# A change to a kernel

A Trainium2 kernel in raw Bass. Each change is traced through the code before it is run; then its result is given, and at the end why.

## The inputs

From the reference program:

~~~python
kernel_name = 'mk_gnn_preln_d4_gnn_r32_be0a08'
~~~

The reference program's inputs, by name, type and shape:

~~~text
x: float32 [3125, 128]
src: int32 [103125]
dst: int32 [103125]
edge_attr_64: float32 [103125, 64]
edge_type_16: int32 [103125]
edge_weight1: float32 [103125, 1]
node_type_8: int32 [3125]
node_vec1: float32 [3125, 1]
L0_gnn_msg_W1: float32 [256, 128]
L0_gnn_msg_b1: float32 [128]
L0_gnn_msg_W2: float32 [128, 128]
L0_gnn_msg_b2: float32 [128]
L0_gnn_upd_W1: float32 [256, 128]
L0_gnn_upd_b1: float32 [128]
L0_gnn_upd_W2: float32 [128, 128]
L0_gnn_upd_b2: float32 [128]
L0_gnn_att_W1: float32 [256, 128]
L0_gnn_att_b1: float32 [128]
L0_gnn_att_W2: float32 [128, 1]
L0_gnn_att_b2: float32 [1]
L0_gnn_glb_W: float32 [128, 128]
L0_gnn_glb_b: float32 [128]
L1_gnn_eps: float32 []
L1_gnn_W1: float32 [128, 128]
L1_gnn_b1: float32 [128]
L1_gnn_gamma: float32 [128]
L1_gnn_beta: float32 [128]
L1_gnn_W2: float32 [128, 128]
L1_gnn_b2: float32 [128]
L2_gnn_type_emb: float32 [8, 128]
L2_gnn_Wk: float32 [256, 128]
L2_gnn_Wq: float32 [256, 128]
L2_gnn_Wv: float32 [256, 128]
L2_gnn_rel_scale: float32 [16, 8]
L2_gnn_Wo: float32 [128, 128]
L2_gnn_bo: float32 [128]
L2_gnn_Wskip: float32 [256, 128]
L2_gnn_gamma: float32 [128]
L2_gnn_beta: float32 [128]
L3_gnn_Wq: float32 [128, 128]
L3_gnn_bq: float32 [128]
L3_gnn_Wk: float32 [128, 128]
L3_gnn_bk: float32 [128]
L3_gnn_Wv: float32 [128, 128]
L3_gnn_bv: float32 [128]
L3_gnn_We: float32 [64, 8]
L3_gnn_be: float32 [8]
L3_gnn_Wc1: float32 [1, 32]
L3_gnn_bc1: float32 [32]
L3_gnn_Wc2: float32 [32, 8]
L3_gnn_bc2: float32 [8]
L3_gnn_Wd1: float32 [1, 16]
L3_gnn_bd1: float32 [16]
L3_gnn_Wd2: float32 [16, 8]
L3_gnn_bd2: float32 [8]
L3_gnn_Wo: float32 [128, 128]
L3_gnn_bo: float32 [128]
L3_gnn_gamma: float32 [128]
L3_gnn_beta: float32 [128]
~~~

## The kernel

This version passes the check below. Parts that the changes do not touch are left out, as marked.

~~~python
import numpy as np
import concourse.bass as bass
from concourse import mybir
from contextlib import ExitStack
f32 = mybir.dt.float32
i32 = mybir.dt.int32
bf16 = mybir.dt.bfloat16
ALU = mybir.AluOpType
ACT = mybir.ActivationFunctionType
AX = mybir.AxisListType
P = 128
N = 3125
E = 103125
F = 128
NB = -(-N // P)
# ... lines 16 to 23 left out
ds = bass.ds
# ... lines 25 to 37 left out
    def sem(self, name):
        self.sems.append(self.nc.alloc_semaphore(name=name))
        return self.sems[-1]
# ... lines 41 to 55 left out
    k["before"] = top.sb("before", [P, P])
# ... lines 57 to 144 left out
class EdgeTerms:
# ... lines 146 to 190 left out
        for to, source in jobs:
# ... lines 192 to 227 left out
    def begin_vector(self, dve):
        nc = self.nc
        dve.sem_inc(self.hots, 2)
# ... lines 231 to 241 left out
    def begin_tensor(self, pe):
        pe.sem_inc(self.turned, 2)
        pe.sem_inc(self.done, 2)
# ... lines 245 to 263 left out
    def begin_scalar(self, act):
        act.sem_inc(self.moved, 2)
        act.sem_inc(self.hidden, 2)
# ... lines 267 to 278 left out
def sort_edges(nc, k, key_col, lo_col, keys, rec, chunk_block, ps, scratch, tag, a, ends, loads):
# ... lines 280 to 283 left out
    with ExitStack() as ctx:
# ... lines 285 to 293 left out
        with ExitStack() as ctx2:
# ... lines 295 to 350 left out
            def _(pe):
                for j in range(2):
                    pe.sem_inc(used[j], 1)
# ... lines 354 to 429 left out
        with ExitStack() as ctx2:
            s = Core(nc, ctx2)
            SLOTS = 4
# ... lines 433 to 437 left out
            run = s.sb("run" + tag, [P, 2, G, NB])
            junk = s.sb("junk" + tag, [P, 2, G, P])
            found = s.sb("found" + tag, [P, 2, G, NB + 2])
# ... lines 441 to 443 left out
            pos = s.sb("pos" + tag, [P, SLOTS, G], i32)
# ... lines 445 to 450 left out
            admitted = s.sem("admitted" + tag)
            sent = [[s.sem(f"sent{j}{g}" + tag) for g in range(G)] for j in range(SLOTS)]
# ... lines 453 to 477 left out
            def _(dve):
                dve.sem_inc(used, 2)
                dve.sem_inc(chosen, 2)
                nc.vector.memset(found[:, :, :, NB + 1], WHOLE)
                def ahead(i, j, n):
# ... lines 483 to 490 left out
                    for g in range(n):
                        last = nc.vector.scalar_tensor_tensor(junk[:, b, g, :], krow[:, b, g, :], key_col[:, ds(at + g, 1)], k["before"][:, :],
                                                              ALU.is_equal, ALU.mult, accum_out=found[:, b, g, NB:NB + 1])
                    last.then_inc(used, 1)
                    terms.hot_types(dve, i, j, n == G)
                def positions(i, j, n, again):
                    b = j % 2
                    if n < G:
                        nc.vector.tensor_scalar(found[:, b, 0:n, NB + 1], pad_col[:, NC - n:NC], WHOLE, None, ALU.add)
                    dve.wait_ge(looked, i * 4 + (j + 1))
                    nc.vector.tensor_tensor(found[:, b, 0:n, 0:NB], ps[:, 2 + b, 0:n * NB].rearrange("p (g t) -> p g t", g=n), hot_hi[:, b, 0:n, :], ALU.mult).then_inc(chosen, 1)
                    dve.wait_ge(chosen, i * 4 + (j + 3))
                    nc.vector.tensor_reduce(slot[:, b, 0:n], found[:, b, 0:n, :], AX.X, ALU.add).then_inc(summed, 1)
# ... lines 504 to 506 left out
                    if again:
                        for g in range(n):
                            dve.wait_ge(sent[j][g], i * 16)
                    dve.wait_ge(split, i * 8 + (2 * j + 2))
                    nc.vector.scalar_tensor_tensor(pos[:, j, 0:n], place[:, b, 0:n], NV + 1 - 1.0 / P, share[:, b, 0:n], ALU.mult, ALU.add).then_inc(placed, 1)
# ... lines 512 to 524 left out
            def _(pe):
                pe.sem_inc(added, 2)
# ... lines 527 to 531 left out
                def step(i, j, n, after):
# ... lines 533 to 543 left out
                    for g in range(n):
                        done = nc.tensor.matmul(ps[:, 2 + b, g * NB:(g + 1) * NB], hot_lo_t[:, b, g, :], run[:, b, g, :],
# ... lines 546 to 555 left out
                        step(i, j, G, (i, j + 1) if j + 1 < SLOTS else (i + 1, 0))
                step(QUADS, 0, G, (QUADS, 1, False))
                step(QUADS, 1, tail, None)
            @block.scalar
            def _(act):
                act.sem_inc(kept, 2)
                def step(i, j, n, after, again):
                    b = j % 2
                    act.wait_ge(counted, i * 4 + (j + 1))
                    nc.scalar.activation(run[:, b, 0:n, :].rearrange("p g t -> p (g t)"), ps[:, 0, 0:n * NB], ACT.Copy).then_inc(copied, 1)
                    if after is not None:
                        terms.fill(act, *after)
                    if again:
                        for g in range(n):
                            act.wait_ge(sent[j][g], i * 16)
                    nc.scalar.activation(out[:, j, 0:n, 0:2], keys[:, ds(i * CH + j * G, n), :], ACT.Copy).then_inc(named, 1)
                    act.wait_ge(terms.done, i * 4 + (j + 3))
                    nc.scalar.activation(out[:, j, 0:n, 2:W_REC], ps[:, 4 + b, 0:n * 3 * H].rearrange("p (g w) -> p g w", g=n), ACT.Copy).then_inc(kept, 1)
                terms.begin_scalar(act)
                terms.fill(act, 0, 0)
                for j in range(SLOTS):
                    step(0, j, G, (0, j + 1) if j + 1 < SLOTS else (1, 0), False)
                with act.Fori(1, QUADS) as i:
                    for j in range(SLOTS):
                        step(i, j, G, (i, j + 1) if j + 1 < SLOTS else (i + 1, 0), True)
                step(QUADS, 0, G, (QUADS, 1, False), True)
                step(QUADS, 1, tail, None, True)
            @block.gpsimd
            def _(pool):
                def step(i, j, n):
                    pool.wait_ge(placed, i * 4 + (j + 1))
                    pool.wait_ge(named, i * 4 + (j + 1))
# ... lines 588 to 595 stand in the diff
                step(QUADS, 0, G)
                step(QUADS, 1, tail)
                for j in range(SLOTS):
                    for g in range(G):
                        pool.wait_ge(sent[j][g], 16 * (QUADS + (j == 0 or (j == 1 and g < tail))))
def sorted_index(nc, k, w, rec, g, a, ps):
    NT = -(-NV // P)
    T = 8
    W = rec.shape[1]
    with ExitStack() as ctx:
        c = Core(nc, ctx)
        r = c.sb("rec_in", [P, NV + 1, W])
        turned_sb = c.sb("loc_t", [P, NT, P], bf16)
        turned_src = c.sb("src_t", [P, NT, P])
        kind = c.sb("node_kind", [T, NP], i32)
        shared = c.sb("kind_hot_then_hidden", [HIDC, NP])
        kind_hot, hid = shared[0:T, :], shared
        row = c.sb("vec_row", [1, NP])
        tet = c.sb("tet_first", [P, NP])
        blk = c.sb("blk_f", [1, NV])
        first = c.sb("first_of", [P, NT])
        ids = r[:, :, :].rearrange("p v w -> p (v w)")[:, 0:NT * P].rearrange("p (t n) -> p t n", t=NT)
        lead = c.sb("lead_id", [1, 1])
        loaded, split, turned, moved, stored = c.sem("rec_loaded"), c.sem("rec_split"), c.sem("loc_turned"), c.sem("loc_moved"), c.sem("loc_stored")
        padded, kind_in, vec_in = c.sem("node_padded"), c.sem("kind_loaded"), c.sem("vec_loaded")
        hotted, tet_made, tet_kept = c.sem("kind_hot"), c.sem("tet_made"), c.sem("tet_kept")
        tet_stored = c.sem("tet_stored")
        vec_made, vec_kept, cons_out, cons_biased = c.sem("vec_made"), c.sem("vec_kept"), c.sem("cons_out"), c.sem("cons_biased")
        scaled, led, based, made, ids_stored = c.sem("blk_scaled"), c.sem("ids_led"), c.sem("ids_based"), c.sem("ids_made"), c.sem("ids_stored")
        block = ctx.enter_context(nc.Block())
        full = NV // P
# ... lines 627 to 939 left out
U = 8
# ... lines 941 to 950 left out
def attention_messages(nc, k, w, g, table, ht, ps, tag):
    with ExitStack() as ctx:
# ... lines 953 to 965 left out
        admitted, passed = c.sem("adm" + tag), c.sem("passed" + tag)
        gathered = [[c.sem(f"gat{j}{q}" + tag) for q in range(U)] for j in range(RING)]
        rows_in = [c.sem(f"rin{j}" + tag) for j in range(2)]
        hots = c.sem("hots" + tag)
        spread = c.sem("spread" + tag)
        summed, cut, dotted = c.sem("summed" + tag), c.sem("cut" + tag), c.sem("dotted" + tag)
        gated, weighted, added = c.sem("gated" + tag), c.sem("weighted" + tag), c.sem("added" + tag)
        block = ctx.enter_context(nc.Block())
        CH = RING * U
        PR = U // 2
        @block.sync
        def _(sp):
            for j in range(RING):
                sp.dma_start(idx[:, j, :], g["src"][:, j * U:(j + 1) * U]).then_inc(indexed[j], 16)
            with sp.Fori(0, LOOPS) as i:
                for j in range(RING):
                    sp.wait_ge(hots, i * RING + (j + 1))
                    sp.dma_start(rows[:, j % 2, :], g["loc_row"][ds((i * CH + j * U) * P, U * P)].rearrange("(o n) -> o n", o=1)
                                 .to_broadcast([P, U * P])).then_inc(rows_in[j % 2], 16)
                    for q in range(U):
                        sp.wait_ge(gathered[j][q], i * 16 + 16)
                    sp.sem_inc(passed, 1)
                    sp.dma_start(idx[:, j, :], g["src"][:, ds(i * CH + (CH + j * U), U)]).then_inc(indexed[j], 16)
            for j in range(RING):
                sp.wait_ge(indexed[j], 16 * (LOOPS + 1))
        @block.gpsimd
        def _(pool):
            with pool.Fori(0, LOOPS) as i:
                for j in range(RING):
                    pool.wait_ge(indexed[j], i * 16 + 16)
                    for q in range(U):
                        if q % 2 == 0:
# ... lines 998 to 1005 stand in the diff
            dve.sem_inc(dotted, CH)
            for t in range(NB):
                dve.wait_ge(row_made, t + 1)
                nc.vector.tensor_tensor(here[:, t, :], ps[:, t % 7, 0:2 * F], w["bias0"][:, :], ALU.add).then_inc(row_kept, 1)
            def hot_nodes(i, j):
                dve.wait_ge(rows_in[j % 2], i * (RING // 2 * 16) + (j // 2 * 16 + 16))
                dve.wait_ge(spread, i * (RING * PR) + (j * PR))
                for at in range(0, U * P, 2 * P):
                    last = nc.vector.tensor_scalar(hot_t[:, j % 2, at:at + 2 * P], rows[:, j % 2, at:at + 2 * P], k["part"][:, 0:1], None, ALU.is_equal)
                last.then_inc(hots, 1)
            def dot_att(i, j, m):
                dve.wait_ge(summed, i * (RING * PR) + (j * PR + m + 1))
                if m == 0:
                    dve.wait_ge(gated, i * RING + (j + 1))
                for q in (2 * m, 2 * m + 1):
                    nc.vector.scalar_tensor_tensor(prod[:, j % 2, q, :], there[:, j, q, F:2 * F], 0.0, w["att_w2"][:, :],
                                                   ALU.max, ALU.mult, accum_out=dot[:, j % 2, q:q + 1]).then_inc(dotted, 1)
            def weigh(i, j, m):
                if m == 0:
                    dve.wait_ge(gated, i * RING + (j + 3))
                    dve.wait_ge(added, i * CH + (j * U + U))
                for q in (2 * m, 2 * m + 1):
                    nc.vector.tensor_scalar(hot_s[:, j % 2, q, :], k["iota"][:, :], g["loc"][:, ds(i * CH + (j * U + q), 1)],
                                            att[:, j % 2, q:q + 1], ALU.is_equal, ALU.mult).then_inc(weighted, 1)
            def combine(i, j, before, after):
                for m in range(PR):
                    if before is not None:
                        weigh(*before, m)
                    for q in (2 * m, 2 * m + 1):
                        dve.wait_ge(gathered[j][q], i * 16 + 16)
                    dve.wait_ge(spread, i * (RING * PR) + (2 * PR + j * PR + m + 1))
# ... lines 1037 to 1056 left out
        def _(act):
            act.sem_inc(cut, RING * PR)
            act.sem_inc(gated, 2)
# ... lines 1060 to 1068 left out
        def _(pe):
            pe.sem_inc(spread, 2 * PR)
            pe.sem_inc(added, 2 * U)
# ... lines 1072 to 1111 left out
def collect(nc, k, ps, acc_t, sums, n_sums, tag, scale=None):
    with ExitStack() as ctx:
# ... lines 1114 to 1118 left out
        def _(dve):
            if n_sums:
                nc.vector.tensor_copy(sums[:, :], wide(ps)[:, NP:NP + n_sums]).then_inc(out, 1)
            else:
                dve.sem_inc(out, 1)
# ... lines 1124 to 1170 left out
class PlaceChunks:
    def __init__(self, nc, k, c, order):
# ... lines 1173 to 1189 left out
        self.sent = c.sem("chunks_sent")
# ... lines 1191 to 1199 left out
        for row, to in ((self.g["src_row"], self.rows[:, :, 0:P]), (self.g["loc_row"], self.near[:, :, :])):
# ... lines 1201 to 1236 left out
    def send(self, pool):
# ... lines 1238 to 1240 left out
        for t in range(TILES1):
            self.nc.gpsimd.indirect_dma_start(self.order.table, bass.IndirectOffsetOnAxis(self.place[:, t:t + 1], 0),
                                              self.rows[:, t, :], None).then_inc(self.sent, 16)
        pool.wait_ge(self.sent, 16 * TILES1)
# ... lines 1245 to 1265 left out
        which, first, count = self.part(n)
# ... lines 1267 to 1273 left out
        which, first, count = self.part(n)
        to = (self.order.src, self.order.loc)[which]
# ... lines 1276 to 1402 left out
TABLES = 4
# ... lines 1404 to 1407 left out
def neighbour_adds(nc, k, order, rows, sums, dense, ps, tag):
    with ExitStack() as ctx:
# ... lines 1410 to 1434 left out
        admitted = c.sem("admitted" + tag)
        sent = [c.sem(f"sent{t}" + tag) for t in range(TABLES)]
# ... lines 1437 to 1453 left out
        def _(dve):
# ... lines 1455 to 1476 left out
            def place(i, h, first):
                dve.wait_ge(shifted, half(i, h, 1) + 1)
                if not first:
                    for t in range(TABLES):
                        dve.wait_ge(sent[t], half(i, h, 16 * QUADS) - 16 * QUADS)
# ... lines 1482 to 1527 left out
        def _(act):
# ... lines 1529 to 1542 left out
            def take(i, h, q, first):
                act.wait_ge(summed, quad(i, h, q + 1))
                if not first:
                    for t in range(TABLES):
                        act.wait_ge(sent[t], i * (32 * QUADS) + 16 * (h * QUADS + q - 2 * QUADS + 1))
# ... lines 1548 to 1646 left out
        def _(pool):
# ... lines 1648 to 1652 left out
            def step(i, h, first):
                pool.wait_ge(placed, half(i, h, 1) + 1)
                for q in range(QUADS):
                    pool.wait_ge(made, quad(i, h, q + 1))
                    for t in range(TABLES):
                        if not (first and h == 0 and q == 0):
                            pool.wait_ge(sent[t], i * (32 * QUADS) + 16 * (h * QUADS + q))
                        pool.sem_inc(admitted, 1)
                        nc.gpsimd.indirect_dma_start(sums[t], bass.IndirectOffsetOnAxis(idx[:, h, 4 * q + t:4 * q + t + 1], 0),
                                                     out[:, h, 4 * q + t, :], None, compute_op=ALU.add).then_inc(sent[t], 16)
# ... lines 1663 to 1667 left out
            for t in range(TABLES):
                pool.wait_ge(sent[t], 32 * QUADS * GROUPS)
# ... lines 1670 to 1778 left out
def edge_products(nc, k, g, table, wide_row, here, width, got, spool, ps, tag, terms=None):
    with ExitStack() as ctx:
# ... lines 1781 to 1787 left out
        indexed, admitted, hots, spread = c.sem("indexed" + tag), c.sem("adm" + tag), c.sem("hots" + tag), c.sem("spread" + tag)
        multiplied, summed = c.sem("multiplied" + tag), c.sem("headed" + tag)
        gathered = [[c.sem(f"gat{j}{q}" + tag) for q in range(U)] for j in range(2)]
# ... lines 1791 to 1809 left out
        def _(act):
            if spool is not None:
                with act.Fori(0, ITERS) as i:
                    for j in range(2):
                        for q in range(U):
                            act.wait_ge(gathered[j][q], i * 16 + 16)
                        act.dma_start(spool[:, ds(i * CH + j * U, U), :], there[:, j, :, F:wide_row]).then_inc(spooled[j], 16)
# ... lines 1817 to 1819 left out
        def _(pool):
            def gather(i, j, again):
                pool.wait_ge(indexed, i * 2 + (j + 1))
                if again and spool is not None:
                    pool.wait_ge(spooled[j], i * 16)
                for q in range(U):
                    if q % 2 == 0:
                        pool.wait_ge(multiplied, i * (2 * PR) + (j * PR + q // 2 + 1))
                        pool.sem_inc(admitted, 1)
                    nc.gpsimd.indirect_dma_start(there[:, j, q, :], None, table,
                                                 bass.IndirectOffsetOnAxis(idx[:, j, q:q + 1], 0)).then_inc(gathered[j][q], 16)
# ... lines 1831 to 1836 left out
        def _(dve):
            dve.sem_inc(hots, 2)
            dve.sem_inc(multiplied, 2 * PR)
# ... lines 1840 to 1845 left out
            def combine(i, j):
# ... lines 1847 to 1851 left out
                for m in range(PR):
                    for q in (2 * m, 2 * m + 1):
                        dve.wait_ge(gathered[j][q], i * 16 + 16)
# ... lines 1855 to 1874 left out
        def _(pe):
            pe.sem_inc(spread, 2 * PR)
# ... lines 1877 to 1892 left out
def hgt_pass(nc, k, g, table, query, rec, low, ps):
    tag = "2"
    GROUPS = RING * LOOPS
    with ExitStack() as ctx:
# ... lines 1897 to 1910 left out
        found = c.sb("found_most" + tag, [P, 2])
# ... lines 1912 to 1917 left out
        admitted, landed, hots, spread = c.sem("adm" + tag), c.sem("landed" + tag), c.sem("hots" + tag), c.sem("spread" + tag)
# ... lines 1919 to 1923 left out
        gathered = [[c.sem(f"fetched{j}_{q}_" + tag) for q in range(U)] for j in range(RING)]
        indexed = [c.sem(f"indexed{j}" + tag) for j in range(RING)]
        rows_in = [c.sem(f"rin{j}" + tag) for j in range(2)]
        rel_in = [c.sem(f"rel_in{j}" + tag) for j in range(2)]
        block = ctx.enter_context(nc.Block())
        CH = RING * U
        HALF = U // 2
        records = rec.rearrange("(p v) w -> p v w", p=P)[:, :, 2 + 2 * H:2 + 3 * H]
        @block.sync
        def _(sp):
            for j in range(RING):
                sp.dma_start(idx[:, j, :], g["src"][:, j * U:(j + 1) * U]).then_inc(indexed[j], 16)
            with sp.Fori(0, LOOPS) as i:
                for j in range(RING):
                    sp.wait_ge(hots, i * RING + (j + 1))
                    sp.dma_start(rows[:, j % 2, :], g["loc_row"][ds((i * CH + j * U) * P, U * P)].rearrange("(o n) -> o n", o=1)
                                 .to_broadcast([P, U * P])).then_inc(rows_in[j % 2], 16)
                    sp.wait_ge(scaled, i * RING + (j + 1))
                    sp.dma_start(rel[:, j % 2, :, :], records[:, ds(i * CH + j * U, U), :]).then_inc(rel_in[j % 2], 16)
                    for q in range(U):
                        sp.wait_ge(gathered[j][q], i * 16 + 16)
                    sp.sem_inc(landed, 1)
                    sp.dma_start(idx[:, j, :], g["src"][:, ds(i * CH + (CH + j * U), U)]).then_inc(indexed[j], 16)
            for j in range(2):
                sp.wait_ge(rel_in[j], 16 * LOOPS * RING // 2)
            for j in range(RING):
                sp.wait_ge(indexed[j], 16 * (LOOPS + 1))
        @block.gpsimd
        def _(pool):
            with pool.Fori(0, LOOPS) as i:
                for j in range(RING):
                    pool.wait_ge(indexed[j], i * 16 + 16)
# ... lines 1956 to 1963 stand in the diff
            dve.sem_inc(scaled, 2)
            dve.sem_inc(placed, RING * PIECES)
            nc.vector.memset(shift[:, :], FAR).then_inc(prepared, 1)
            nc.vector.memset(low[:, :], FAR).then_inc(prepared, 1)
            nc.vector.tensor_scalar(empty[:, :], g["loc"][:, :], 0.0, -FAR, ALU.is_lt, ALU.mult).then_inc(prepared, 1)
            nc.vector.tensor_copy(begun[:, :], g["block"][:, :].rearrange("o (n u) -> o n u", u=U)[:, :, 0]).then_inc(prepared, 1)
            for t in range(NB):
                dve.wait_ge(row_made, t + 1)
                nc.vector.tensor_copy(here[:, t, :], ps[:, t % 7, 0:F]).then_inc(row_kept, 1)
            dve.wait_ge(starts, 1)
            nc.vector.tensor_copy(begun_all[:, :], ps[:, WORK, 0:GROUPS]).then_inc(prepared, 1)
            dve.wait_ge(prepared, 5)
            nc.vector.tensor_tensor(passed[:, :, :], k["iota"][:, None, 0:NB].to_broadcast([P, GROUPS, NB]),
                                    begun_all[:, :].rearrange("p (n o) -> p n o", o=1).to_broadcast([P, GROUPS, NB]), ALU.is_lt).then_inc(prepared, 1)
            dve.wait_ge(prepared, 6)
            nc.vector.tensor_scalar(passed[:, :, :], passed[:, :, :], 2 * FAR, FAR, ALU.mult, ALU.subtract).then_inc(prepared, 1)
            dve.wait_ge(prepared, 7)
            def targets(i, j):
                dve.wait_ge(rows_in[j % 2], i * (RING // 2 * 16) + (j // 2 * 16 + 16))
                for at in range(0, U * P, PIECE * P):
                    last = nc.vector.tensor_scalar(hot_t[:, j % 2, at:at + PIECE * P], rows[:, j % 2, at:at + PIECE * P], k["part"][:, 0:1], None, ALU.is_equal)
                last.then_inc(hots, 1)
            def product(i, j, h):
                for q in range(h * HALF, (h + 1) * HALF):
                    dve.wait_ge(gathered[j][q], i * 16 + 16)
                dve.wait_ge(spread, i * (2 * RING) + (2 * j + h + 1))
                nc.vector.tensor_tensor(prod[:, j % 2, h * HALF:(h + 1) * HALF, :], there[:, j, h * HALF:(h + 1) * HALF, 0:F],
                                        ps[:, WORK, :].rearrange("p (q f) -> p q f", q=HALF), ALU.mult).then_inc(multiplied, 1)
            def logits(i, j, first):
                at = i * CH + j * U
                b = j % 2
                dve.wait_ge(multiplied, i * (2 * RING) + (2 * j + 2))
# ... lines 1996 to 2012 left out
            def running(i, j, first):
                b = j % 2
                dve.wait_ge(turned, i * RING + (j + 1))
                nc.vector.tensor_reduce(found[:, b:b + 1], ps[:, WORK, 0:P], AX.X, ALU.max).then_inc(reduced, 1)
# ... lines 2017 to 2019 left out
                nc.vector.scalar_tensor_tensor(shift[:, b:b + 1], found[:, b:b + 1], -1.0, shift[:, 1 - b:2 - b], ALU.mult, ALU.min).then_inc(shifted, 1)
# ... lines 2021 to 2228 left out
SEGS = P // H
SEGC = NV // SEGS
SEGE = SEGC * P
BIG = 1.5e38
def edge_scores(nc, k, g, table, rec, gid, here, run, most, total, spool, ps):
    WIDTH = F + H
    with ExitStack() as ctx:
# ... lines 2236 to 2261 left out
        whole, has, early, pos, hot_seg = run["whole"], run["has"], run["early"], run["pos"], run["hot_seg"]
        order = c.sb("block_order", [1, NV], i32)
        ordered, indexed, admitted = c.sem("blocks_ordered"), c.sem("indexed3"), c.sem("adm3")
        hots, spread, multiplied, reduced = c.sem("hots3"), c.sem("spread3p"), c.sem("multiplied3"), c.sem("headed3")
        added, scaled, scored, flipped = c.sem("term_added3"), c.sem("cons_scaled3"), c.sem("scored3"), c.sem("flipped3")
        gathered = [[c.sem(f"gat3{j}{q}") for q in range(U)] for j in range(RING)]
        rows_in = [c.sem(f"rin3{j}") for j in range(2)]
        terms_in = [c.sem(f"terms_in3{j}") for j in range(2)]
        compared, opened, led, topped = c.sem("ids_compared"), c.sem("gate_opened"), c.sem("run_led"), c.sem("run_topped")
        lowered, gapped, faded, lifted = c.sem("whole_lowered"), c.sem("gap_made"), c.sem("fade_made"), c.sem("gaps_lifted")
        based, summed, laid_out = c.sem("sum_based"), c.sem("run_summed"), c.sem("run_laid")
        turned_back = c.sem("run_turned")
        stored = [c.sem(f"run_stored{n}") for n in range(2)]
        ids_in, ranked = c.sem("ids_in"), c.sem("last_ranked")
        block = ctx.enter_context(nc.Block())
        PR = U // 2
        CC = RING // 2
        records = rec.rearrange("(p v) w -> p v w", p=P)[:, 0:NV, 2:2 + 2 * H].rearrange("p (s c) w -> p c s w", s=SEGS)
        loc_rows = g["loc_row"].rearrange("(s c p) -> c s p", s=SEGS, p=P)
        src = g["src"][:, 0:NV].rearrange("p (s c) -> p c s", s=SEGS)
        @block.sync
        def _(sp):
            with sp.Fori(0, LOOPS) as i:
                for j in range(RING):
                    half = slice(j % 2 * U, (j % 2 + 1) * U)
                    sp.wait_ge(hots, i * RING + (j + 1))
                    sp.dma_start(rows[:, j % 2, :].rearrange("q (s p) -> q s p", p=P),
                                 loc_rows[ds(i * CC + j // 2, 1), half, :].to_broadcast([P, U, P])).then_inc(rows_in[j % 2], 16)
                    sp.wait_ge(scored, i * RING + (j + 1))
                    sp.dma_start(term[:, j % 2, :, :], records[:, ds(i * CC + j // 2, 1), half, :].rearrange("p o s w -> p (o s) w")).then_inc(terms_in[j % 2], 16)
            for j in range(2):
                sp.wait_ge(terms_in[j], 16 * SEGC)
        @block.gpsimd
        def _(pool):
            with pool.Fori(0, LOOPS) as i:
                for j in range(RING):
                    pool.wait_ge(indexed, i * RING + (j + 1))
# ... lines 2299 to 2306 stand in the diff
            dve.sem_inc(scored, 2)
            dve.sem_inc(multiplied, RING * PR)
            for j in range(RING):
                nc.vector.tensor_copy(idx[:, j, :], src[:, j // 2, j % 2 * U:(j % 2 + 1) * U]).then_inc(indexed, 1)
            nc.vector.tensor_copy(order[:, :].rearrange("o (c s) -> o c s", s=SEGS), g["block"][:, :].rearrange("o (s c) -> o c s", s=SEGS)).then_inc(ordered, 1)
            nc.vector.tensor_copy(here[:, :, F:WIDTH], g["cons"][:, :, :]).then_inc(ordered, 1)
            nc.vector.tensor_scalar(ends[:, :], k["iota"][:, 0:SEGS], 1.0, float(SEGC), ALU.add, ALU.mult).then_inc(ordered, 1)
            dve.wait_ge(ordered, 3)
            nc.vector.memset(most[:, 1, P:P + 1], -BIG)
            nc.vector.memset(total[:, 1, P:P + 1], 0.0)
            nc.vector.memset(whole[:, :], BIG)
            nc.vector.scalar_tensor_tensor(rank[:, :], g["count"][:, :], -1.0, g["begin"][:, :], ALU.add, ALU.add).then_inc(ranked, 1)
            nc.vector.tensor_scalar(has[:, :], g["count"][:, :], 0.0, None, ALU.is_gt)
            dve.wait_ge(ranked, 1)
            nc.vector.tensor_scalar(rank_i[:, :], rank[:, :], 0.0, None, ALU.max).then_inc(ranked, 1)
            dve.wait_ge(ranked, 2)
            nc.vector.tensor_scalar(place[:, :], rank_i[:, :], P - 1, None, ALU.bitwise_and).then_inc(ranked, 1)
            nc.vector.tensor_scalar(chunk[:, :], rank_i[:, :], 7, None, ALU.arith_shift_right).then_inc(ranked, 1)
            dve.wait_ge(ranked, 4)
            nc.vector.tensor_tensor(reach[:, :, :], chunk[:, :].rearrange("p (t o) -> p t o", o=1).to_broadcast([P, NB, SEGS]),
                                    ends[:, None, :].to_broadcast([P, NB, SEGS]), ALU.is_ge).then_inc(ranked, 1)
            dve.wait_ge(ranked, 5)
            nc.vector.tensor_reduce(seg[:, :], reach[:, :, :], AX.X, ALU.add).then_inc(ranked, 1)
            dve.wait_ge(ranked, 6)
            nc.vector.tensor_tensor(hot_seg[:, :, :], seg[:, :].rearrange("p (t o) -> p t o", o=1).to_broadcast([P, NB, SEGS]),
                                    k["iota"][:, None, 0:SEGS].to_broadcast([P, NB, SEGS]), ALU.is_equal)
            nc.vector.scalar_tensor_tensor(rank[:, :], seg[:, :], -float(SEGE), g["begin"][:, :], ALU.mult, ALU.add).then_inc(ranked, 1)
            nc.vector.scalar_tensor_tensor(chunk_f[:, :], seg[:, :], -float(SEGC), chunk[:, :], ALU.mult, ALU.add).then_inc(ranked, 1)
            dve.wait_ge(ranked, 8)
            nc.vector.tensor_scalar(early[:, :], rank[:, :], 0.0, None, ALU.is_lt).then_inc(ranked, 1)
            nc.vector.scalar_tensor_tensor(seg_at[:, :], chunk_f[:, :], float(P), place[:, :], ALU.mult, ALU.add).then_inc(ranked, 1)
            dve.wait_ge(ranked, 10)
            nc.vector.tensor_scalar(early[:, :], early[:, :], 2 * BIG, BIG, ALU.mult, ALU.subtract).then_inc(ranked, 1)
            nc.vector.scalar_tensor_tensor(pos[:, :], seg_at[:, :], float(SEGS), seg[:, :], ALU.mult, ALU.add).then_inc(ranked, 1)
# ... lines 2341 to 2369 left out
            def combine(i, j, more, fold=None):
                b = j % 2
                for m in range(PR):
                    for q in (2 * m, 2 * m + 1):
                        dve.wait_ge(gathered[j][q], i * 16 + 16)
# ... lines 2375 to 2414 left out
        def _(act):
            for s in range(SEGS):
                act.dma_start(ids[s * H:(s + 1) * H, :], gid[s * SEGE:(s + 1) * SEGE + 1].rearrange("(o n) -> o n", o=1).to_broadcast([H, SEGE + 1])).then_inc(ids_in, 16)
            def fold(i, n, again):
# ... lines 2419 to 2429 left out
                act.dma_start(spool[ds(t * (P * SEGS), P * SEGS), :].rearrange("(p s) w -> p s w", s=SEGS), laid[:, n, :, :]).then_inc(stored[n], 16)
# ... lines 2431 to 2438 left out
        def _(pe):
            pe.sem_inc(spread, 2 * PR)
            pe.sem_inc(flipped, 2)
            pe.sem_inc(turned_back, 2)
# ... lines 2443 to 2495 left out
            turn_back(LOOPS - 1, 0)
            flip(LOOPS - 1, 1)
            turn_back(LOOPS - 1, 1)
def last_stage(nc, k, w, run, spool, ht, xt, out, ps):
    LAST = N - (NB - 1) * P
    VALS = 2 * H
    with ExitStack() as ctx:
        c = Core(nc, ctx)
        found_rows = c.sb("run_found", [P, NB, VALS])
        v_rows = c.sb("v_rows", [P, NB, F])
        cen_h = c.sb("cen_h", [P, NP])
        fin = c.sb("fin_t", [P, NP])
        wide_row = c.sb("out_rows_then_picked", [P, 2, NB * H * SEGS])
        orow = wide_row[:, 0, :].rearrange("p (t f) -> p t f", f=F)
        picked = wide_row
        carried_in = c.sb("carried_in", [P, 2, NB, H])
        wo_t = c.sb("wo_turned", [F, F])
        wo_c = c.sb("wo_centred", [F, F])
        line = c.sb("end_line", [1, 3, P])
        run_m = c.sb("end_most", [1, P + 1])
        run_s = c.sb("end_total", [1, P + 1])
        part = c.sb("end_parts", [1, 2, P])
        joint = c.sb("joint_most", [P, NB, H])
        scale = c.sb("joint_scale", [P, 2, NB, H])
        mass = c.sb("mass", [P, NB, H])
        inv = c.sb("mass_inv", [P, NB, H])
        agg = c.sb("agg3", [P, 2, 4, F])
        agg_t = c.sb("agg_t3", [P, 2, 512])
        cen = c.sb("cen_last", [P, len(SPANS), 512])
        sq = c.sb("sq_last", [P, 2, 512])
        root = c.sb("root_last", [4, 2, P])
# ... lines 2527 to 2536 stand in the diff
        blocks = [range(a // P, b // P) for a, b in SPANS]
# ... lines 2538 to 2545 stand in the diff
                last = nc.tensor.transpose(ps[0:1, 7, n * P:(n + 1) * P], col, k["ident"][:, :])
            last.then_inc(ends_turned, 1)
            nc.tensor.transpose(ps[:, 6, 128:256], w["l3_Wo"][:, :], k["ident"][:, :]).then_inc(turned, 1)
            pe.wait_ge(weight_kept, 1)
            nc.tensor.matmul(ps[:, 6, 256:384], wo_t[:, :], k["centre"][:, :], start=True, stop=True).then_inc(weight_made, 1)
            for s in range(SP):
                if s == SP - 1:
                    pe.wait_ge(weight_kept, 2)
                for n, t in enumerate(blocks[s]):
                    last = nc.tensor.matmul(ps[:, s, n * P:(n + 1) * P], ht[:, t * P:(t + 1) * P], w["l3_Wv"][:, :], start=True, stop=True,
                                            skip_group_check=True)
                last.then_inc(v_made, 1)
            pe.wait_ge(line_step, 10)
            nc.tensor.matmul(ps[:, 7, 0:P], k["ones"][0:1, :], run_m[:, 0:P], start=True, stop=True, skip_group_check=True)
            nc.tensor.matmul(ps[:, 7, P:2 * P], k["ones"][0:1, :], run_s[:, 0:P], start=True, stop=True, skip_group_check=True).then_inc(spread, 1)
            pe.wait_ge(moved, 1)
            for s, (a, b) in enumerate(SPANS):
                pe.wait_ge(v_kept, s + 1)
                nc.tensor.matmul(ps[:, s, 0:b - a], k["centre"][:, :], fin[:, a:b], start=True, stop=True, skip_group_check=True).then_inc(cen_made, 1)
            for n in range(SP + 4):
                if n < SP:
                    pe.wait_ge(weighed, n + 1)
                    pe.wait_ge(cen_kept, n + 1)
                    for q in range(len(blocks[n])):
                        last = nc.tensor.transpose(ps[:, n, q * P:(q + 1) * P], agg[:, n % 2, q, :], k["ident"][:, :])
                    last.then_inc(agg_turned, 1)
                if 0 <= n - 1 < SP:
                    s, size = n - 1, len(blocks[n - 1]) * P
                    pe.wait_ge(agg_kept, s + 1)
                    nc.tensor.matmul(ps[:, s, 0:size], wo_c[:, :], agg_t[:, s % 2, 0:size], start=True, stop=True, skip_group_check=True).then_inc(projected, 1)
                if 0 <= n - 2 < SP:
# ... lines 2577 to 2596 left out
        def _(dve):
            nc.vector.tensor_scalar(fin[:, :], ht[:, :], w["l3_bo"][:, 0:1], None, ALU.add).then_inc(moved, 1)
            dve.wait_ge(ends_turned, 1)
            for n in range(3):
                nc.vector.tensor_copy(line[:, n, :].rearrange("o (h s) -> o s h", h=H), ps[0:1, 7, n * P:(n + 1) * P].rearrange("o (s h) -> o s h", h=H)).then_inc(line_step, 1)
            nc.vector.memset(run_m[:, 0:1], -BIG).then_inc(line_step, 1)
            nc.vector.memset(run_s[:, 0:1], 0.0).then_inc(line_step, 1)
            dve.wait_ge(line_step, 5)
            nc.vector.tensor_tensor_scan(run_m[:, 1:P + 1], line[:, 1, :], line[:, 0, :], -BIG, ALU.min, ALU.max).then_inc(line_step, 1)
            dve.wait_ge(line_step, 6)
            nc.vector.tensor_tensor(part[:, 0, :], line[:, 0, :], run_m[:, 1:P + 1], ALU.subtract).then_inc(line_step, 1)
            nc.vector.tensor_tensor(part[:, 1, :], line[:, 1, :], run_m[:, 0:P], ALU.min).then_inc(line_step, 1)
            dve.wait_ge(line_step, 8)
            nc.vector.tensor_tensor(part[:, 1, :], part[:, 1, :], run_m[:, 1:P + 1], ALU.subtract).then_inc(line_step, 1)
            for s, (a, b) in enumerate(SPANS):
                dve.wait_ge(v_made, s + 1)
                many = len(blocks[s])
                nc.vector.tensor_tensor(v_rows[:, blocks[s][0]:blocks[s][0] + many, :], ps[:, s, 0:b - a].rearrange("p (t f) -> p t f", f=F),
                                        w["l3_bv"][:, None, :].to_broadcast([P, many, F]), ALU.add).then_inc(v_kept, 1)
                if s == 0:
                    dve.wait_ge(lifted, 1)
                    nc.vector.tensor_tensor(line[:, 0, :], line[:, 2, :], part[:, 0, :], ALU.mult).then_inc(massed, 1)
                    dve.wait_ge(massed, 1)
                    nc.vector.tensor_tensor_scan(run_s[:, 1:P + 1], part[:, 1, :], line[:, 0, :], 0.0, ALU.mult, ALU.add).then_inc(line_step, 1)
            nc.vector.tensor_scalar(xt[:, :], xt[:, :], w["l3_beta"][:, 0:1], None, ALU.add)
            dve.wait_ge(spread, 1)
            for n in range(2):
                nc.vector.tensor_tensor(picked[:, n, :].rearrange("p (t h s) -> p t h s", t=NB, h=H),
                                        run["hot_seg"][:, :, None, :].to_broadcast([P, NB, H, SEGS]),
                                        ps[:, 7, n * P:(n + 1) * P].rearrange("p (o h s) -> p o h s", o=1, h=H).to_broadcast([P, NB, H, SEGS]), ALU.mult).then_inc(node_step, 1)
            for n in range(2):
                dve.wait_ge(node_step, n + 1)
                nc.vector.tensor_reduce(carried_in[:, n, :, :], picked[:, n, :].rearrange("p (t h s) -> p t h s", t=NB, h=H), AX.X, ALU.add).then_inc(node_step, 1)
            dve.wait_ge(node_step, 3)
# ... lines 2631 to 2637 stand in the diff
            nc.vector.tensor_tensor(scale[:, 1, :, :], carried_in[:, 0, :, :], joint[:, :, :], ALU.subtract).then_inc(node_step, 1)
            dve.wait_ge(node_lifted, 1)
            nc.vector.tensor_tensor(mass[:, :, :], found_rows[:, :, H:VALS], scale[:, 0, :, :], ALU.mult).then_inc(node_step, 1)
            nc.vector.tensor_tensor(inv[:, :, :], carried_in[:, 1, :, :], scale[:, 1, :, :], ALU.mult).then_inc(node_step, 1)
            dve.wait_ge(node_step, 10)
            nc.vector.tensor_tensor(mass[:, :, :], mass[:, :, :], inv[:, :, :], ALU.add).then_inc(node_step, 1)
            dve.wait_ge(node_step, 11)
            nc.vector.tensor_scalar(inv[:, :, :], mass[:, :, :], 0.5, None, ALU.max).then_inc(node_step, 1)
            dve.wait_ge(node_step, 12)
            nc.vector.reciprocal(inv[:, :, :], inv[:, :, :]).then_inc(node_step, 1)
            nc.vector.tensor_tensor(mass[:, :, :], mass[:, :, :], run["has"][:, :].rearrange("p (t o) -> p t o", o=1).to_broadcast([P, NB, H]), ALU.mult).then_inc(node_step, 1)
            dve.wait_ge(node_step, 14)
            nc.vector.tensor_tensor(mass[:, :, :], mass[:, :, :], inv[:, :, :], ALU.mult).then_inc(node_step, 1)
            dve.wait_ge(node_step, 15)
            for n in range(SP + 4):
                if n < SP:
                    many, at = len(blocks[n]), blocks[n][0]
                    if n >= 2:
                        dve.wait_ge(agg_turned, n - 1)
                    nc.vector.tensor_tensor(agg[:, n % 2, 0:many, :].rearrange("p t (h d) -> p (t h) d", h=H),
                                            v_rows[:, at:at + many, :].rearrange("p t (h d) -> p (t h) d", h=H),
                                            mass[:, at:at + many, :].rearrange("p t (h o) -> p (t h) o", o=1).to_broadcast([P, many * H, DH]), ALU.mult).then_inc(weighed, 1)
                if 0 <= n - 2 < SP:
                    s = n - 2
                    a, b = SPANS[s]
                    dve.wait_ge(projected, s + 1)
                    nc.vector.tensor_tensor(cen[:, s, 0:b - a], ps[:, s, 0:b - a], cen_h[:, a:b], ALU.add).then_inc(centred, 1)
                if 0 <= n - 3 < SP:
                    s = n - 3
                    dve.wait_ge(rooted, s + 1)
                    nc.vector.reciprocal(root[:, s % 2, :], root[:, s % 2, :]).then_inc(inverted, 1)
# ... lines 2669 to 2676 left out
        def _(act):
# ... lines 2678 to 2686 left out
            act.wait_ge(node_step, 8)
            nc.scalar.activation(scale[:, :, :, :], scale[:, :, :, :], ACT.Exp).then_inc(node_lifted, 1)
# ... lines 2689 to 2719 left out
def layer3(nc, k, w, g, rec, table, xt, out, ps):
    with ExitStack() as ctx:
        c = Core(nc, ctx)
        ht = c.sb("ht3", [P, NP])
        spool = c.dram("run_spool", [SEGC * P * SEGS, 2 * H])
        run = {"pos": c.sb("run_pos", [P, NB], i32), "hot_seg": c.sb("hot_seg", [P, NB, SEGS]), "early": c.sb("early", [P, NB]),
# ... lines 2726 to 2729 left out
        with ExitStack() as rctx:
# ... lines 2731 to 2733 left out
            edge_scores(nc, k, g, table, rec, g["ids"], here, run, most, total, spool, ps)
        ends = {"most": most[:, 1, P:P + 1], "total": total[:, 1, P:P + 1], "whole": run["whole"][:, :],
                "pos": run["pos"], "hot_seg": run["hot_seg"], "early": run["early"], "has": run["has"]}
        last_stage(nc, k, w, ends, spool, ht, xt, out, ps)
# ... lines 2738 to 2803 left out
~~~

## The check

Each version is built for the chip and then run in the instruction-level simulator with its race detector on. The run must end, and the outputs must be finite and agree with the reference within bounds. A version can fail by a data race, a semaphore race, a deadlock, NaN or inf, wrong values, a read of memory that it has not written, or a refusal by the build. The simulator fills memory that was never written with NaN and refuses most reads of bytes that still belong to an earlier tile. The race detector takes semaphore waits and drains, with what follows from them, as order. Queue order serves between TensorE's matmuls and transposes, except in the row-tile case below; on another engine it does not order a compute instruction's write after an earlier compute instruction's read, whatever the distance. It also counts as data races, when nothing orders them, two engines on one PSUM bank and 32-partition quadrant, reads included; two matmuls from different row tiles of one tiling mode into one bank and quadrant; and two Pool instructions in which different Q7 cores both read or both write the same 16 partitions, the cores being counted from each operand's start partition. A wait on an engine's compute instruction covers its earlier compute instructions. Most reads of SBUF or PSUM bytes last written under another tensor's name are refused, padding included.

## Change 1, to the kernel above

~~~diff
--- before.py
+++ after.py
@@ -588,8 +588,12 @@
                     pool.wait_ge(kept, i * 4 + (j + 3))
                     pool.sem_inc(admitted, 1)
                     for g in range(n):
+                        if g >= 2:
+                            pool.wait_ge(sent[j][g - 2], i * 16 + 16)
+                        pool.sem_inc(admitted, 1)
                         nc.gpsimd.indirect_dma_start(rec, bass.IndirectOffsetOnAxis(pos[:, j, g:g + 1], 0),
                                                      out[:, j, g, :], None).then_inc(sent[j][g], 16)
+                    pool.wait_ge(sent[j][n - 2], i * 16 + 16)
                 with pool.Fori(0, QUADS) as i:
                     for j in range(SLOTS):
                         step(i, j, G)
@@ -998,8 +1002,14 @@
                             pool.wait_ge(cut, i * RING * PR + (j * PR + q // 2 + 1))
                         pool.wait_ge(dotted, i * CH + (j * U + q + 1))
                         pool.sem_inc(admitted, 1)
+                        if q >= 2:
+                            pool.wait_ge(gathered[j][q - 2], i * 16 + 16)
+                        elif q == 1 and j:
+                            pool.wait_ge(gathered[j - 1][U - 1], i * 16 + 16)
+                        pool.sem_inc(admitted, 1)
                         nc.gpsimd.indirect_dma_start(there[:, j, q, :], None, table,
                                                      bass.IndirectOffsetOnAxis(idx[:, j, q:q + 1], 0)).then_inc(gathered[j][q], 16)
+                    pool.wait_ge(gathered[j][U - 2], i * 16 + 16)
         @block.vector
         def _(dve):
             dve.sem_inc(hots, 2)
@@ -1956,8 +1966,14 @@
                     pool.wait_ge(placed, i * (RING * PIECES) + ((j + 1) * PIECES))
                     pool.sem_inc(admitted, 1)
                     for q in range(U):
+                        if q >= 2:
+                            pool.wait_ge(gathered[j][q - 2], i * 16 + 16)
+                        elif q == 1 and j:
+                            pool.wait_ge(gathered[j - 1][U - 1], i * 16 + 16)
+                        pool.sem_inc(admitted, 1)
                         nc.gpsimd.indirect_dma_start(there[:, j, q, :], None, table,
                                                      bass.IndirectOffsetOnAxis(idx[:, j, q:q + 1], 0)).then_inc(gathered[j][q], 16)
+                    pool.wait_ge(gathered[j][U - 2], i * 16 + 16)
         @block.vector
         def _(dve):
             dve.sem_inc(hots, 2)
@@ -2299,8 +2315,14 @@
                     pool.wait_ge(multiplied, i * (RING * PR) + (j * PR + PR))
                     pool.sem_inc(admitted, 1)
                     for q in range(U):
+                        if q >= 2:
+                            pool.wait_ge(gathered[j][q - 2], i * 16 + 16)
+                        elif q == 1 and j:
+                            pool.wait_ge(gathered[j - 1][U - 1], i * 16 + 16)
+                        pool.sem_inc(admitted, 1)
                         nc.gpsimd.indirect_dma_start(there[:, j, q, :], None, table,
                                                      bass.IndirectOffsetOnAxis(idx[:, j, q:q + 1], 0)).then_inc(gathered[j][q], 16)
+                    pool.wait_ge(gathered[j][U - 2], i * 16 + 16)
         @block.vector
         def _(dve):
             dve.sem_inc(hots, 2)
@@ -2527,10 +2549,11 @@
         turned, weight_kept, weight_made = c.sem("wo_turned"), c.sem("wo_kept"), c.sem("wo_centred")
         v_made, v_kept, moved, cen_made, cen_kept = c.sem("v_made"), c.sem("v_kept"), c.sem("h_moved"), c.sem("hc_made"), c.sem("hc_kept")
         ends_turned, line_step, lifted, spread = c.sem("ends_turned"), c.sem("line_steps"), c.sem("line_lifted"), c.sem("carry_spread")
-        found, node_step, node_lifted, massed = c.sem("runs_found"), c.sem("node_steps"), c.sem("node_lifted"), c.sem("massed")
+        node_step, node_lifted, massed = c.sem("node_steps"), c.sem("node_lifted"), c.sem("massed")
         weighed, agg_turned, agg_kept, projected = c.sem("weighed3"), c.sem("agg_turned3"), c.sem("agg_kept3"), c.sem("projected3")
         centred, squared, var_ready, rooted = c.sem("centred_last"), c.sem("squared_last"), c.sem("var_last"), c.sem("rooted_last")
         inverted, returned, normed, finished = c.sem("inverted_last"), c.sem("returned_last"), c.sem("normed_last"), c.sem("finished_last")
+        paced, founds = c.sem("paced_last"), [c.sem(f"runs_found{n}") for n in range(2)]
         out_turned, out_kept, stored = c.sem("out_turned3"), c.sem("out_kept3"), c.sem("out_stored")
         block = ctx.enter_context(nc.Block())
         SP = len(SPANS)
@@ -2538,8 +2561,12 @@
         @block.gpsimd
         def _(pool):
             for t in range(NB):
-                nc.gpsimd.indirect_dma_start(found_rows[:, t, :], None, spool, bass.IndirectOffsetOnAxis(run["pos"][:, t:t + 1], 0)).then_inc(found, 16)
-            pool.wait_ge(found, 16 * NB)
+                if t >= 2:
+                    pool.wait_ge(founds[t % 2], 16 * (t // 2))
+                pool.sem_inc(paced, 1)
+                nc.gpsimd.indirect_dma_start(found_rows[:, t, :], None, spool, bass.IndirectOffsetOnAxis(run["pos"][:, t:t + 1], 0)).then_inc(founds[t % 2], 16)
+            pool.wait_ge(founds[0], 16 * ((NB + 1) // 2))
+            pool.wait_ge(founds[1], 16 * (NB // 2))
         @block.tensor
         def _(pe):
             for n, col in enumerate((run["most"], run["whole"], run["total"])):
@@ -2631,7 +2658,8 @@
             nc.vector.tensor_tensor(carried_in[:, 0, :, :], carried_in[:, 0, :, :],
                                     run["early"][:, :].rearrange("p (t o) -> p t o", o=1).to_broadcast([P, NB, H]), ALU.min).then_inc(node_step, 1)
             dve.wait_ge(node_step, 5)
-            dve.wait_ge(found, 16 * NB)
+            dve.wait_ge(founds[0], 16 * ((NB + 1) // 2))
+            dve.wait_ge(founds[1], 16 * (NB // 2))
             nc.vector.tensor_tensor(joint[:, :, :], found_rows[:, :, 0:H], carried_in[:, 0, :, :], ALU.max).then_inc(node_step, 1)
             dve.wait_ge(node_step, 6)
             nc.vector.tensor_tensor(scale[:, 0, :, :], found_rows[:, :, 0:H], joint[:, :, :], ALU.subtract).then_inc(node_step, 1)
~~~

### Trace

1. The hunks in order.
 - Sort scatter, pool `step`: before each scatter with `g >= 2` a wait on `sent[j][g - 2]`, one more `sem_inc(admitted)` per scatter, and after the group a wait on `sent[j][n - 2]`.
 - `attention_messages` gather: waits on `gathered[j][q - 2]`, or on `gathered[j - 1][U - 1]` at `q == 1 and j`, another `admitted` increment, and a closing wait on `gathered[j][U - 2]`.
 - `hgt_pass` gather: the same lines.
 - `edge_scores` gather: the same lines.
 - `last_stage` semaphores: `found` goes; `paced` and `founds[0..1]` come.
 - `last_stage` pool: waits by parity of `t`, a `paced` increment, increments moved to `founds[t % 2]`, two closing waits.
 - `last_stage` vector: one wait on `found` becomes two on `founds`.
 No buffer, bank, shape or operand of an instruction changes.

2. Sort scatter, body. `sent[j][g]` is raised only by `.then_inc(sent[j][g], 16)`, once per step of slot `j`. At i = 0, j = 0, G = 4 (derived in step 3): g = 0 and g = 1 go without a new wait; g = 2 waits `sent[0][0] >= 16`, raised by the g = 0 scatter issued just before; g = 3 waits `sent[0][1] >= 16`; the closing wait is `sent[0][2] >= 16`. At i = 25 each target is 416, which is 26 scatters, and 26 have been issued. In the tail call i = QUADS, the target is 16*QUADS + 16, and slot 0 has had QUADS + 1 scatters. Every awaited scatter is already on its way, so the pool waits only for its own DMAs.

3. Is `n - 2` a legal index with a reachable count in `step(QUADS, 1, tail)`? If tail were 1, `sent[1][-1]` would name `sent[1][G - 1]`, which gets no scatter at trip QUADS, and the pool would stop for ever. The definitions of G, QUADS and tail are left out, so they must be bounded from printed lines. E / P = 805.66, so 806 real chunks. The loops cover 4*G*QUADS + G + tail chunks. PSUM use shows `ps[:, 0]`, `ps[:, 2 + b]` and `ps[:, 4 + b]`. G = 4 fits the 806 chunks, which suggests G = 4. Then 806 = 16*50 + 4 + 2, so QUADS = 50 and tail = 2. Padded totals such as 816 or 832 leave 12 beyond G at QUADS = 50 or 51, which is no tail of at most 4. With tail = 2 the index is 0, and the wait is `sent[1][0] >= 816`, met by the scatter at g = 0 of this very step. G = 5 would give tail 1. The suspicion closes on this derivation at G = 4, not on a printed constant, so some doubt stays.

4. Can a different increment meet these waits? Two DMAs in flight on one semaphore would be the danger; the Trainium skill's DMA page states that completions on 16 engines fill a shared count early. Here the scatter of trip i + 1 on `sent[j][g]` comes after `placed` and `named`, and the Vector and Scalar engines raise those only after `wait_ge(sent[j][g], i * 16)`. One scatter per semaphore is in flight. The new waits stand before any later increment on the pool queue. Closed.

5. `attention_messages`. At i = 0, j = 0: q = 0 and q = 1 take no new wait (`j` is 0), q = 2 waits `gathered[0][0] >= 16`, q = 7 waits `gathered[0][5] >= 16`, and after the loop comes `gathered[0][6] >= 16`. At j = 1, q = 1 waits `gathered[0][7] >= 16`, issued as the last gather of j = 0. At i = 1, j = 0, the counts are 32 and each semaphore gets its second gather before the wait on it. On the last trip i = LOOPS - 1 the target is 16*LOOPS, equal to the total raised. The last gather of a trip, `gathered[RING - 1][7]`, has no new pool wait at j = 0, but the old waits of sync and `combine` on it remain.

6. Can the extra pool waits close a cycle? For q the old waits `cut`, `dotted` depend on consumers of earlier groups. The consumer's `combine` for (i, j) waits for `gathered[j][q]`, which a DMA already issued raises with no help from the pool's later instructions. The new waits come after the old ones and depend on nothing but issued DMAs, whose index bytes were covered by `indexed[j]`. No edge returns to the pool. Reuse of `idx[:, j, :]` is still held by the sync engine's eight waits.

7. `hgt_pass` and `edge_scores`. Both run `i` from 0 with one gather per (i, j, q), so the counts of step 5 hold. In `edge_scores` the pool waits `indexed`, `multiplied` first, unchanged. At i = 1, j = 0, q = 2: target `gathered[0][0] >= 32`, second gather issued. At the last trip target 16*LOOPS again. The names `gathered` and `admitted` exist in each function's printed lines.

8. The extra `admitted` increments: does any engine wait on `admitted`? No printed line does; the unprinted ones cannot be checked. In attention it now rises twice per q. No value is reset or compared in the printed code.

9. `last_stage`, with NB = 25. t = 0 raises `founds[0]`, t = 1 `founds[1]`. t = 2 waits `founds[0] >= 16`; t = 3 waits `founds[1] >= 16`; t = 12 waits `founds[0] >= 96`, six even gathers (0 to 10), right; t = 24 waits `founds[0] >= 192`, twelve even gathers (0 to 22). So each semaphore has one gather in flight. Final values are 13*16 = 208 and 12*16 = 192; `16 * ((NB + 1) // 2)` is 208 and `16 * (NB // 2)` is 192.

10. The Vector engine reads `found_rows` in `joint` after both waits, so all 25 gathers are covered. The later read for `mass` follows on the same waits. A remaining use of `found` would be a name error, yet the printed uses are all replaced. The spool rows and `run["pos"]` were written in the previous block, where the ordering of these writes is not altered. The semaphore count grows by two among some 33 of this function, against the 256 on the core, of which some are reserved.

11. Weighing. Every hunk only adds order or splits a count in two. The riskiest new line is `pool.wait_ge(sent[j][n - 2], i * 16 + 16)` in the tail call; it closes with `step(QUADS, 1, tail)` at tail = 2, by 806 = 16*50 + 4 + 2. The forecast is that the version passes.

Verdict before the run: it passes the check (chance of passing: 93 in 100).

### Result

The version passed the check. It also gave the right result on a Trainium2 chip.

## Why change 1 passed

A near version failed with a semaphore race:

~~~text
SemaphoreRace: Pool (I-19218) waits for semaphore $122 runs_found >= 16, which can be met by Pool (I-19212) (incremented it to 16) and also by Pool (I-19216) (incremented it to 32): on hardware the wait may pass after either.
~~~

From that version to this one:

~~~diff
--- before.py
+++ after.py
@@ -2550,9 +2550,9 @@
         v_made, v_kept, moved, cen_made, cen_kept = c.sem("v_made"), c.sem("v_kept"), c.sem("h_moved"), c.sem("hc_made"), c.sem("hc_kept")
         ends_turned, line_step, lifted, spread = c.sem("ends_turned"), c.sem("line_steps"), c.sem("line_lifted"), c.sem("carry_spread")
-        found, node_step, node_lifted, massed = c.sem("runs_found"), c.sem("node_steps"), c.sem("node_lifted"), c.sem("massed")
+        node_step, node_lifted, massed = c.sem("node_steps"), c.sem("node_lifted"), c.sem("massed")
         weighed, agg_turned, agg_kept, projected = c.sem("weighed3"), c.sem("agg_turned3"), c.sem("agg_kept3"), c.sem("projected3")
         centred, squared, var_ready, rooted = c.sem("centred_last"), c.sem("squared_last"), c.sem("var_last"), c.sem("rooted_last")
         inverted, returned, normed, finished = c.sem("inverted_last"), c.sem("returned_last"), c.sem("normed_last"), c.sem("finished_last")
-        paced = c.sem("paced_last")
+        paced, founds = c.sem("paced_last"), [c.sem(f"runs_found{n}") for n in range(2)]
         out_turned, out_kept, stored = c.sem("out_turned3"), c.sem("out_kept3"), c.sem("out_stored")
         block = ctx.enter_context(nc.Block())
@@ -2563,8 +2563,9 @@
             for t in range(NB):
                 if t >= 2:
-                    pool.wait_ge(found, 16 * (t - 1))
+                    pool.wait_ge(founds[t % 2], 16 * (t // 2))
                 pool.sem_inc(paced, 1)
-                nc.gpsimd.indirect_dma_start(found_rows[:, t, :], None, spool, bass.IndirectOffsetOnAxis(run["pos"][:, t:t + 1], 0)).then_inc(found, 16)
-            pool.wait_ge(found, 16 * NB)
+                nc.gpsimd.indirect_dma_start(found_rows[:, t, :], None, spool, bass.IndirectOffsetOnAxis(run["pos"][:, t:t + 1], 0)).then_inc(founds[t % 2], 16)
+            pool.wait_ge(founds[0], 16 * ((NB + 1) // 2))
+            pool.wait_ge(founds[1], 16 * (NB // 2))
         @block.tensor
         def _(pe):
@@ -2658,5 +2659,6 @@
                                     run["early"][:, :].rearrange("p (t o) -> p t o", o=1).to_broadcast([P, NB, H]), ALU.min).then_inc(node_step, 1)
             dve.wait_ge(node_step, 5)
-            dve.wait_ge(found, 16 * NB)
+            dve.wait_ge(founds[0], 16 * ((NB + 1) // 2))
+            dve.wait_ge(founds[1], 16 * (NB // 2))
             nc.vector.tensor_tensor(joint[:, :, :], found_rows[:, :, 0:H], carried_in[:, 0, :, :], ALU.max).then_inc(node_step, 1)
             dve.wait_ge(node_step, 6)
~~~

The place most easily broken is the gather loop of `last_stage`, where a pool wait now stands between gathers that are still in flight. The line that keeps it right is `.then_inc(founds[t % 2], 16)`, with the wait `pool.wait_ge(founds[t % 2], 16 * (t // 2))` before the next increment of the same semaphore. At t = 2 the wait is `founds[0] >= 16`, and only the gather of t = 0 has been issued on `founds[0]`; the gather of t = 1 counts on `founds[1]`. Each semaphore therefore has one gather in flight.

The near version kept one `found` and waited `16 * (t - 1)`. At t = 2 that is 16, with the gathers of t = 0 and t = 1 both in flight. The message says this: `runs_found >= 16` can be met by I-19212, which raised it to 16, and by I-19216, which raised it to 32; likely these are the first two gathers. The rule comes from the message, and the Trainium skill's DMA page gives the hardware ground: with two DMAs in flight on one semaphore, early engine completions of the second fill the first's count.

The kernel before the change also shared `found`, but its printed waits asked only for the full `16 * NB`, which needs every gather. The other new waits use one semaphore per slot and index.

The trace in hindsight. The forecast was right. Step 9 decided it, with the rule's danger named in step 4: each parity semaphore has one gather in flight, and the totals are 208 and 192. Those recount correctly from NB = 25. Step 3 rested on left-out definitions of G, QUADS and tail; "which suggests G = 4" was inference, though QUADS = 50 and tail = 2 fit the 806 chunks, and the run settles that the tail wait is reachable. Step 8 left unprinted waits on `admitted` open; the pass settles that none breaks the check. Step 10's "some 33 of this function" is right: the printed semaphore lines, with the change, make 33 (3 + 5 + 4 + 3 + 4 + 4 + 4 + 3 + 3).

To carry over. When waits are added between DMAs that were previously awaited only by their full total, check for each wait value that every increment it does not count is ordered after the wait or after the increments it counts; here a distance of two needs two semaphores.
